# A change to a kernel

A Trainium2 kernel in raw Bass. Each change is traced through the code before it is run; then its result is given, and at the end why.

## The inputs

From the reference program:

~~~python
kernel_name = 'mk_adj_preln_d2_adj_r2_2b9f6e'
~~~

The reference program's inputs, by name, type and shape:

~~~text
x: float32 [3327, 256]
adj: float32 [3327, 3327]
L0_gnn_W_sa: float32 [256, 256]
L0_gnn_a_sa: float32 [1, 512]
L0_gnn_W_gcnb: float32 [256, 256]
L0_gnn_b_gcnb: float32 [256]
L0_gnn_Wa: float32 [1, 512]
L0_gnn_ba: float32 [1]
L0_gnn_Wb: float32 [1, 512]
L0_gnn_bb: float32 [1]
L1_gnn_W: float32 [256, 256]
L1_gnn_b: float32 [256]
~~~

## The kernel

This version passes the check below. Parts that the changes do not touch are left out, as marked.

~~~python
from contextlib import ExitStack
import concourse.bass as bass
from concourse import mybir
F32 = mybir.dt.float32
F16 = mybir.dt.float16
BF16 = mybir.dt.bfloat16
U32 = mybir.dt.uint32
ALU = mybir.AluOpType
ACT = mybir.ActivationFunctionType
P = 128
QUAD = 32
LN_EPS = 1e-5
SUM_EPS = 1e-5
SLOPE = 0.01
def gnn_kernel(nc, x, adj, W_sa, a_sa, W_g, b_g, Wa, ba, Wb, bb, W1, b1, out):
    N, D = x.shape
    PAIRS = -(-N // (2 * P))
    TILES = 2 * PAIRS
    QN = TILES * QUAD
    HALVES = D // P
    LAST = PAIRS - 1
    RING = 8
    LAG = 6
    ONE, G0, T0, HIW = D, D + 2, 2 * D + 2, 2 * D + 4
    LOW = 2 * D + 2
    GROUPS = [(0, 2), (2, 4), (4, 8), (8, PAIRS)]
    BATCHES = [(0, 1), (1, 2), (2, 3), (3, 4), (4, 5), (5, 7), (7, 9), (9, PAIRS)]
    CHUNKS = [(0, 6), (6, PAIRS)]
    SPREAD = [(1, 7), (7, PAIRS)]
    NC = len(CHUNKS)
    ORDER = [LAST - 1, LAST] + list(range(LAST - 1))
    def chunk_of(u):
        return [c for c, (a, b) in enumerate(CHUNKS) if a <= u < b][0]
    def batch_of(i):
        return [n for n, (a, b) in enumerate(BATCHES) if a <= i < b][0]
    def group_of(i):
        return [g for g, (a, b) in enumerate(GROUPS) if a <= i < b][0]
    with ExitStack() as ctx:
        def sb(name, shape, dt=F32):
            return ctx.enter_context(nc.sbuf_tensor(name, shape, dt))
        def ps(name, banks=1):
            return ctx.enter_context(nc.psum_tensor(name, [P, banks * 512], F32))
        def sem(name):
            return ctx.enter_context(nc.semaphore(name))
        sl_store = nc.dram_tensor("sl_store", [PAIRS, 2 * P], F32, kind="Internal").ap()
        adjT_store = nc.dram_tensor("adjT_store", [PAIRS, P, PAIRS * 256], U32, kind="Internal").ap()
        xs = sb("xs", [P, TILES, D])
        HI = sb("HI", [P, TILES, HIW], F16)
        LO = sb("LO", [P, TILES, LOW], F16)
        HI1 = sb("HI1", [P, TILES, D], F16)
        LO1 = sb("LO1", [P, TILES, D], F16)
        stage = sb("stage", [P, 2, 4, QN], BF16)
        adjT = [sb(f"adjT{k}", [P, PAIRS, 2, P, 2], BF16) for k in range(2)]
        Z = sb("Z", [P, RING, 2, 2 * P])
        E2 = sb("E2", [P, RING, 2, 2 * P], BF16)
        srw = sb("srw", [P, TILES, 6])
        sr99 = sb("sr99", [P, TILES])
        sr01 = sb("sr01", [P, TILES])
        el = sb("el", [P, TILES])
        bst = sb("bst", [P, 2, 2, 6])
        mv = sb("mv", [P, PAIRS, 2, 2])
        ve = sb("ve", [P, PAIRS, 2])
        rstd = sb("rstd", [P, PAIRS, 2])
        nmr = sb("nmr", [P, PAIRS, 2])
        unused = sb("unused", [P, 1])
        halfs = sb("halfs", [P, PAIRS, 2])
        epss = sb("epss", [P, PAIRS, 2])
        hf = sb("hf", [P, 2, 2, D])
        hTh = sb("hTh", [P, 2, HALVES, 2 * P], F16)
        hTl = sb("hTl", [P, 2, HALVES, 2 * P], F16)
        ident = sb("ident", [P, P])
        w6 = sb("w6", [P, 6, HALVES])
        w6rest = sb("w6rest", [P, 6, HALVES])
        w6s = sb("w6s", [P, HALVES, 18], BF16)
        scored = sb("scored", [P, 2, 6])
        bias6 = sb("bias6", [P, 6])
        wrows = sb("wrows", [8, P])
        ones = sb("ones", [P, P])
        diag = sb("diag", [P, 2, P])
        bgrep = sb("bgrep", [P, D])
        b1rep = sb("b1rep", [P, D])
        wabs = sb("wabs", [P, 4])
        wmax0 = sb("wmax0", [P, 4])
        wmax = sb("wmax", [P, 4])
        winv = sb("winv", [P, 4])
        wh = sb("wh", [P, HALVES, 2 * D], F16)
        wl = sb("wl", [P, HALVES, 2 * D], F16)
        w1h = sb("w1h", [P, HALVES, D], F16)
        w1l = sb("w1l", [P, HALVES, D], F16)
        degs = sb("degs", [P, TILES])
        degm = sb("degm", [P, TILES])
        drp = sb("drp", [P, TILES])
        drw = sb("drw", [P, TILES])
        selfw = sb("selfw", [P, TILES])
        tcol = sb("tcol", [P, 2, 2])
        ssum = sb("ssum", [P, 2])
        rs = sb("rs", [P, 2])
        rsg = sb("rsg", [P, 2])
        zg = sb("zg", [P, 2, 2])
        eg = sb("eg", [P, 2, 2])
        eg1 = sb("eg1", [P, 2, 2])
        gate = sb("gate", [P, 2, 2])
        gscale = sb("gscale", [P, 2, 2])
        ub = sb("ub", [P, 2, D])
        wm = sb("wm", [P, 2, D])
        wx = sb("wx", [P, 2, D])
        late = sb("late", [P, 8, D])
        wsg = [late[:, 0:2], late[:, 2:4]]
        w1 = late[:, 4:6]
        arep = late[:, 6:8].rearrange("p k d -> p (k d)")
        hp = late[:, 0:2]
        hpw = late[:, 2:4]
        osb = [late[:, 4:6], late[:, 6:8]]
        prod = [wm[:, 0], wm[:, 1], wx[:, 0], wx[:, 1]]
        wdiag = ub[:].rearrange("p e d -> p (e d)").bitcast(BF16)[:, 0:4 * P].rearrange("p (k n) -> p k n", k=4)
        ones16 = ones[:].bitcast(BF16).rearrange("p (n w) -> p n w", w=2)[:, :, 1]
        slw = LO1[:].rearrange("p (m e) d -> p m (e d)", e=2).bitcast(F32)
        adj1 = [adjT[1][:], adjT[0][:],
                stage[:].rearrange("p e b q -> p (e b q)").rearrange("p (u e i v) -> p u e i v", u=PAIRS, e=2, v=2)]
        accE = ps("accE", 2)
        accA = [ps("accA0", 2), ps("accA1", 2)]
        tp = ps("tp")
        pw = ps("pw")
        dn = accA[1]
        def bank(t, e):
            return t[:, 512 * e:512 * e + 512]
# ... lines 127 to 154 left out
        hf_ok = sem("hf_ok")
        hT_ps = sem("hT_ps")
        hTh_ok = sem("hTh_ok")
        hTl_ok = sem("hTl_ok")
        proj = sem("proj")
        srw_ok = sem("srw_ok")
# ... lines 161 to 166 left out
        el_ok = sem("el_ok")
        dn_ps = sem("dn_ps")
        hi_ok = sem("hi_ok")
        lo_ok = sem("lo_ok")
# ... lines 171 to 186 left out
        unit_done = sem("unit_done")
        a_done = sem("a_done")
        zg_ok = sem("zg_ok")
        eg_ok = sem("eg_ok")
        gate_c = sem("gate_c")
        gate_ok = sem("gate_ok")
        gscale_ok = sem("gscale_ok")
        ub_ok = sem("ub_ok")
        bg_ok = sem("bg_ok")
        rs_c = sem("rs_c")
        rs_ok = sem("rs_ok")
        rsg_ok = sem("rsg_ok")
        wm_ok = sem("wm_ok")
        wx_ok = sem("wx_ok")
        half_ok = sem("half_ok")
        x1_ok = sem("x1_ok")
        hf1_ok = sem("hf1_ok")
        hT1_ps = sem("hT1_ps")
        hT1h_ok = sem("hT1h_ok")
        hT1l_ok = sem("hT1l_ok")
        dn1_ps = sem("dn1_ps")
        hi1_ok = sem("hi1_ok")
        lo1_ok = sem("lo1_ok")
        adj_ld = [[sem(f"adj_ld{c}_{b}") for b in range(3)] for c in range(NC)]
        part_done = [sem(f"part_done{c}") for c in range(NC)]
        hp_ok = sem("hp_ok")
        hpw_c = sem("hpw_c")
        hpw_ok = sem("hpw_ok")
        bgb_ok = sem("bgb_ok")
        tcol_ok = sem("tcol_ok")
        degm_ok = sem("degm_ok")
        drp_ok = sem("drp_ok")
        drw_ok = sem("drw_ok")
        selfw_ok = sem("selfw_ok")
        tile_done = sem("tile_done")
        y_ok = sem("y_ok")
        o_ok = sem("o_ok")
        o_out = [sem("o_out0"), sem("o_out1")]
        def load_x(engine, g, quadrants=range(4)):
            u0, u1 = GROUPS[g]
            for b in quadrants:
                full = u1 if (b < 3 or u1 < PAIRS) else PAIRS - 1
                src = bass.AP(x.tensor, (QN * b + 64 * u0) * D, [[2 * D, QUAD], [64 * D, full - u0], [1, 2 * D]])
                dst = xs[32 * b:32 * b + 32, 2 * u0:2 * full, :].rearrange("p (u v) d -> p u (v d)", v=2)
# ... lines 231 to 238 left out
        def x_count(g):
            return 16 * (4 if g < len(GROUPS) - 1 else 6)
        def adj_count(m, c):
            return 16 * (4 * (m + 1) if m < LAST else 4 * LAST + 12)
        def out_count(k, b):
            return 16 * sum({LAST: 3, LAST - 2: 2}.get(ORDER[j], 1) for j in range(k + 1) if j % 2 == b)
        block = ctx.enter_context(nc.Block())
        @block.sync
        def _(sp):
            load_x(sp, 0, (0, 1))
            sp.dma_start(wsg[0], W_sa.rearrange("(h p) o -> p h o", p=P)).then_inc(wsg_in, 16)
            for k, w in enumerate((ba, bb)):
                sp.dma_start(bias6[:, 1 + k:2 + k], bass.AP(w.tensor, 0, [[0, P], [1, 1]])).then_inc(bias_in, 16)
            sp.dma_start(w1, W1.rearrange("(h p) o -> p h o", p=P)).then_inc(w1_in, 16)
            sp.wait_ge(wsg_in, 32)
            sp.wait_ge(pads, 2)
            load_x(sp, 1)
            load_x(sp, 2)
            load_x(sp, 3)
            def spread_left(g):
                a, b = SPREAD[g]
                sp.wait_ge(srw_ok, b)
                sp.dma_start(bass.AP(sl_store.tensor, 2 * P * a, [[1, P], [P, 2 * (b - a)]]), srw[:, 2 * a:2 * b, 3],
                             allow_slow_non_contiguous=True).then_inc(sl_out[g], 16)
                sp.wait_ge(sl_out[g], 16)
                sp.dma_start(slw[:, a:b], bass.AP(sl_store.tensor, 2 * P * a, [[0, P], [2 * P, b - a], [1, 2 * P]])
                             ).then_inc(sl_in[g], 16)
            def keep_adj(m):
                sp.wait_ge(tr_ok, NC * (m + 1))
                sp.dma_start(adjT_store[m], adjT[m % 2][:].rearrange("p u e i v -> p (u e i v)").bitcast(U32)
                             ).then_inc(stored[m % 2], 16)
            sp.dma_start(bgrep[:], bass.AP(b_g.tensor, 0, [[0, P], [1, D]])).then_inc(rep_in, 16)
            sp.dma_start(b1rep[:], bass.AP(b1.tensor, 0, [[0, P], [1, D]])).then_inc(rep_in, 16)
            sp.wait_ge(adj_in[1], adj_count(1, 1))
            spread_left(0)
            keep_adj(0)
            spread_left(1)
            for m in range(1, LAST - 1):
                keep_adj(m)
            for b in range(2):
                sp.wait_ge(stored[b], 16 * len(range(b, LAST - 1, 2)))
            sp.wait_ge(tr_ok, NC * PAIRS)
            for k in range(2, PAIRS):
                for c, (u0, u1) in enumerate(CHUNKS):
                    if k >= 3:
                        sp.wait_ge(part_done[c], k - 2)
                    dst = adj1[k % 3][:, u0:u1].rearrange("p u e i v -> p (u e i v)").bitcast(U32)
                    sp.dma_start(dst, adjT_store[ORDER[k], :, 256 * u0:256 * u1]).then_inc(adj_ld[c][k % 3], 16)
        @block.gpsimd
        def _(pool):
            pool.memset(ident[:], 0.0).then_inc(id0, 1)
            pool.memset(ones[:], 1.0).then_inc(consts, 1)
            pool.memset(halfs[:], -0.5).then_inc(consts, 1)
            pool.memset(epss[:], LN_EPS).then_inc(consts, 1)
            pool.memset(HI[:, :, ONE:G0], 1.0).then_inc(consts, 1)
            pool.wait_ge(id0, 1)
            pool.affine_select(out=ident[:], in_=ident[:], compare_op=ALU.not_equal, fill=1.0, base=0,
                               pattern=[[-1, P]], channel_multiplier=1).then_inc(consts, 1)
            def load_adj(m, c):
                u0, u1 = CHUNKS[c]
                if m >= 1:
# ... lines 300 to 303 left out
                for b in range(4):
                    w0, w1_ = 64 * u0, min(64 * u1, QN if b < 3 else QN - 1)
                    base = m * 64 * N + QN * b + w0
                    if m < LAST:
# ... lines 308 to 314 left out
            def inv_stds(n):
                a, b = BATCHES[n]
                pool.wait_ge(stats, b)
                pool.tensor_tensor(ve[:, a:b], mv[:, a:b, :, 1], epss[:, 0:b - a], ALU.add).then_inc(vplus, 1)
                pool.wait_ge(vplus, n + 1)
                pool.tensor_tensor(rstd[:, a:b], ve[:, a:b], halfs[:, 0:b - a], ALU.pow).then_inc(rstd_ok, 1)
            def score_parts(i):
                pool.wait_ge(srw_ok, i + 1)
                tiles = slice(2 * i, 2 * i + 2)
                pool.tensor_scalar(sr99[:, tiles], srw[:, tiles, 0], 1.0 - SLOPE, None, ALU.mult).then_inc(sr99_ok, 1)
                pool.tensor_scalar(sr01[:, tiles], srw[:, tiles, 0], -SLOPE, None, ALU.mult).then_inc(sr99_ok, 1)
            def gate_columns(i):
# ... lines 327 to 335 left out
                pool.tensor_tensor(LO[:, tiles, 2 * D:LOW], tcol[:], HI[:, tiles, T0:HIW],
                                   ALU.subtract).then_inc(tc_ok, 1)
            def score_weight_parts():
                pool.wait_ge(wprep, 2 * HALVES)
                pool.wait_ge(w6_ok, 2)
                part = [w6s[:, :, 6 * j:6 * j + 6].rearrange("p h k -> p k h") for j in range(3)]
                pool.tensor_copy(part[0], w6[:]).then_inc(w6s_ok, 1)
                pool.wait_ge(w6s_ok, 1)
                pool.tensor_tensor(w6rest[:], w6[:], part[0], ALU.subtract).then_inc(w6r_ok, 1)
                pool.wait_ge(w6r_ok, 1)
                pool.tensor_copy(part[1], w6rest[:]).then_inc(w6s_ok, 1)
                pool.wait_ge(w6s_ok, 2)
                pool.tensor_tensor(part[2], w6rest[:], part[1], ALU.subtract).then_inc(w6s_ok, 1)
            pool.wait_ge(consts, 5)
            inv_stds(0)
# ... lines 351 to 366 left out
            def with_bias(m):
                pool.wait_ge(gate_ok, m + 1)
                if m == 0:
                    pool.wait_ge(rep_in, 32)
                else:
                    pool.wait_ge(wx_ok, m)
                for e in range(2):
# ... lines 374 to 378 left out
            def residual(m):
                pool.wait_ge(wx_ok, m + 1)
                pool.tensor_scalar(wx[:], wx[:], 0.5, 0.5, ALU.mult, ALU.add).then_inc(half_ok, 1)
                pool.wait_ge(half_ok, m + 1)
                tiles = slice(2 * m, 2 * m + 2)
                pool.tensor_tensor(xs[:, tiles], xs[:, tiles], wx[:], ALU.add).then_inc(x1_ok, 1)
            def inv_std1(m):
                pool.wait_ge(stats1, m + 1)
                pool.tensor_tensor(ve[:, m], mv[:, m, :, 1], epss[:, 0], ALU.add).then_inc(vplus1, 1)
                pool.wait_ge(vplus1, m + 1)
                pool.tensor_tensor(rstd[:, m], ve[:, m], halfs[:, 0], ALU.pow).then_inc(rstd1_ok, 1)
# ... lines 390 to 421 left out
        def _(act):
# ... lines 423 to 429 left out
            def norm(i):
                act.wait_ge(x_in[group_of(i)], x_count(group_of(i)))
                act.wait_ge(nmr_ok, batch_of(i) + 1)
                if i >= 2:
                    act.wait_ge(hT_ps, i - 1)
                for e in range(2):
                    act.activation(hf[:, i % 2, e], xs[:, 2 * i + e], ACT.Relu, bias=nmr[:, i, e:e + 1],
                                   scale=rstd[:, i, e:e + 1]).then_inc(hf_ok, 1)
            def turned(i):
                act.wait_ge(hT_ps, i + 1)
                if i >= 2:
                    act.wait_ge(dn_ps, 2 * i - 2)
                act.activation(hTh[:, i % 2].rearrange("p h n -> p (h n)"), tp[:], ACT.Copy).then_inc(hTh_ok, 1)
            def first_weights(k):
                act.wait_ge(winv_ok, 1 if k < 2 else 2)
                src = wsg[k] if k < 2 else w1
                dst = wh[:, :, k * D:(k + 1) * D] if k < 2 else w1h[:]
                act.activation(dst, src, ACT.Copy, scale=winv[:, (0, 1, 3)[k]:(0, 1, 3)[k] + 1]).then_inc(whi_ok, 1)
            def first_halves(i):
                src = dn[:].rearrange("p (e k d) -> p e k d", e=2, k=2)
                for e in range(2):
                    act.wait_ge(dn_ps, 2 * i + e + 1)
                    dst = bass.AP(HI[:].tensor, (2 * i + e) * HIW, [[TILES * HIW, P], [G0, 2], [1, D]])
                    act.activation(dst, src[:, e], ACT.Copy).then_inc(hi_ok, 1)
            def left_first():
                act.wait_ge(wide, 1)
                act.activation(slw[:, 0], bank(accE, 1)[:, 0:2 * P], ACT.Copy).then_inc(left_ok, 1)
            def leaky(m, u):
                n = m * PAIRS + u
                if n == 0:
                    act.wait_ge(left_ok, 1)
                if u == 0 and m in [a for a, _ in SPREAD]:
                    act.wait_ge(sl_in[[a for a, _ in SPREAD].index(m)], 16)
                if m == 0:
# ... lines 464 to 471 left out
            def expo(m, u):
                n = m * PAIRS + u
                act.wait_ge(pl_ok, n + 1)
                for v in range(2):
                    t = 2 * u + v
                    ins = act.activation(Z[:, n % RING, v], Z[:, n % RING, v], ACT.Exp, bias=sr01[:, t:t + 1],
                                         scale=-1.0)
                ins.then_inc(exp_ok, 1)
            def gate_exp(m):
                act.wait_ge(zg_ok, m + 1)
                act.activation(eg[:], zg[:], ACT.Exp, scale=-1.0).then_inc(eg_ok, 1)
            def gated_b(m):
                act.wait_ge(gscale_ok, m + 1)
                if m >= 1:
                    act.wait_ge(bg_ok, m)
                act.activation(degs[:, 2 * m:2 * m + 2], accA[m % 2][:].rearrange("p (e n) -> p e n", e=2)[:, :, 0],
                               ACT.Copy)
                for e in range(2):
                    act.activation(ub[:, e], bank(accA[m % 2], e)[:, 2:D + 2], ACT.Copy,
                                   scale=gscale[:, e, 1:2]).then_inc(ub_ok, 1)
            def half_tanh(m):
                act.wait_ge(wm_ok, 2 * m + 2)
                if m >= 1:
                    act.wait_ge(x1_ok, m)
                act.activation(wx[:], wm[:], ACT.Tanh, scale=0.5).then_inc(wx_ok, 1)
            def norm1(m):
                act.wait_ge(x1_ok, m + 1)
                act.wait_ge(nmr1_ok, m + 1)
                act.wait_ge(hT1_ps, m) if m else act.wait_ge(hT_ps, PAIRS)
                for e in range(2):
                    act.activation(hf[:, 0, e], xs[:, 2 * m + e], ACT.Relu, bias=nmr[:, m, e:e + 1],
                                   scale=rstd[:, m, e:e + 1]).then_inc(hf1_ok, 1)
            def turned1(m):
                act.wait_ge(hT1_ps, m + 1)
                act.wait_ge(dn1_ps, m) if m else act.wait_ge(dn_ps, 2 * PAIRS)
                act.activation(hTh[:, 0].rearrange("p h n -> p (h n)"), tp[:], ACT.Copy).then_inc(hT1h_ok, 1)
            def first_halves1(m):
                act.wait_ge(dn1_ps, m + 1)
                act.activation(HI1[:, 2 * m:2 * m + 2, :], pw[:].rearrange("p (e d) -> p e d", e=2),
                               ACT.Copy).then_inc(hi1_ok, 1)
            norm(0)
            turned(0)
            first_weights(0)
            first_weights(1)
            norm(1)
            for s in range(PAIRS + 5):
                if s == 0:
                    first_halves(0)
                if s + 1 < PAIRS:
                    turned(s + 1)
                if s + 2 < PAIRS:
                    norm(s + 2)
                if 0 <= s - 4 < PAIRS:
                    expo(0, s - 4)
                if 0 < s < PAIRS:
                    first_halves(s)
                if s == 1:
                    left_first()
                if 0 <= s - 3 < PAIRS:
                    leaky(0, s - 3)
                if s == 9:
                    first_weights(2)
            act.wait_ge(srw_ok, PAIRS)
            act.activation(el[:], srw[:, :, 3], ACT.Exp, scale=SLOPE).then_inc(el_ok, 1)
            gate_exp(0)
            gated_b(0)
            for m in range(1, PAIRS):
                for u in range(PAIRS + 1):
                    if u == 1 and m >= 2:
                        norm1(m - 2)
                    if u == 6 and m >= 3:
                        first_halves1(m - 3)
                    if u == 7:
                        half_tanh(m - 1)
                    if u == 9:
                        gate_exp(m)
                        if m >= 2:
                            turned1(m - 2)
                    if u == 12:
                        gated_b(m)
                    if u < PAIRS:
                        leaky(m, u)
                    if u >= 1:
                        expo(m, u - 1)
            norm1(LAST - 1)
            first_halves1(LAST - 2)
            half_tanh(LAST)
            turned1(LAST - 1)
            first_halves1(LAST - 1)
            norm1(LAST)
            turned1(LAST)
            first_halves1(LAST)
            def store_out(k):
                m = ORDER[k]
                if k == LAST:
                    for e in range(2):
                        act.wait_ge(o_ok, k + 1 + e)
                        dst = bass.AP(out.tensor, (m * 64 + e) * D, [[QN * D, 4], [2 * D, QUAD], [1, D]])
                        act.dma_start(dst, osb[k % 2][:, e]).then_inc(o_out[k % 2], 16)
                    return
                act.wait_ge(o_ok, k + 1)
                if m < LAST:
                    dst = bass.AP(out.tensor, m * (64 * D), [[QN * D, 4], [2 * D, QUAD], [1, 2 * D]])
                    act.dma_start(dst, osb[k % 2].rearrange("p e d -> p (e d)")).then_inc(o_out[k % 2], 16)
                    return
                dst = bass.AP(out.tensor, m * (64 * D), [[QN * D, 3], [2 * D, QUAD], [1, 2 * D]])
                act.dma_start(dst, osb[k % 2][0:96].rearrange("p e d -> p (e d)")).then_inc(o_out[k % 2], 16)
                dst = bass.AP(out.tensor, (3 * QN + 64 * m) * D, [[2 * D, QUAD - 1], [1, 2 * D]])
                act.dma_start(dst, osb[k % 2][96:P - 1].rearrange("p e d -> p (e d)")).then_inc(o_out[k % 2], 16)
                dst = bass.AP(out.tensor, (N - 1) * D, [[D, 1], [1, D]])
                act.dma_start(dst, osb[k % 2][P - 1:P, 0]).then_inc(o_out[k % 2], 16)
# ... lines 583 to 587 left out
        def _(pe):
            def transposes(dst, src):
                for h in range(HALVES):
                    for e in range(2):
                        ins = pe.transpose(dst[:, (2 * h + e) * P:(2 * h + e + 1) * P],
                                           src[:, e, h * P:(h + 1) * P], ident[:])
                return ins
            def turn(i):
                pe.wait_ge(hf_ok, 2 * i + 2)
                if i >= 1:
                    pe.wait_ge(hTl_ok, i)
                transposes(tp, hf[:, i % 2]).then_inc(hT_ps, 1)
            def keep_busy(n):
                for _ in range(n):
                    pe.matmul(accA[0][:, 0:2 * P], ones[:].bitcast(BF16)[:, 0:P], ones[:].bitcast(BF16), start=True,
                              stop=True)
            def turn_weights():
                pe.wait_ge(wrows_in, 32)
                pe.transpose(pw[:, 0:8], wrows[:], ident[0:8, 0:8]).then_inc(wturn, 1)
            def project(i):
                if i == 0:
                    pe.wait_ge(w6s_ok, 3)
                pe.wait_ge(hTl_ok, i + 1)
                if i >= 1:
                    pe.wait_ge(srw_ok, i)
                for e in range(2):
                    for h in range(HALVES):
                        rows = slice(e * P, (e + 1) * P)
                        pe.matmul(pw[:, 18 * e:18 * e + 18], hTh[:, i % 2, h, rows], w6s[:, h], start=(h == 0),
                                  stop=False)
                        ins = pe.matmul(pw[:, 18 * e:18 * e + 12], hTl[:, i % 2, h, rows], w6s[:, h, 0:12],
                                        start=False, stop=(h == HALVES - 1))
                ins.then_inc(proj, 1)
            def widen_first():
                pe.wait_ge(diag_ok, 1)
                pe.matmul(bank(accE, 1)[:, 0:2 * P], ones[:], diag[:].rearrange("p e n -> p (e n)"), start=True,
                          stop=True).then_inc(wide, 1)
            def dense(i):
                if i == 0:
                    pe.wait_ge(wlo_ok, 2)
                pe.wait_ge(hTl_ok, i + 1)
                for e in range(2):
                    if i >= 1:
                        pe.wait_ge(lo_ok, 2 * i - 1 + e)
                    rows = slice(e * P, (e + 1) * P)
                    for h in range(HALVES):
                        pe.matmul(bank(dn, e), hTh[:, i % 2, h, rows], wh[:, h], start=(h == 0), stop=False)
                        pe.matmul(bank(dn, e), hTh[:, i % 2, h, rows], wl[:, h], start=False, stop=False)
                        ins = pe.matmul(bank(dn, e), hTl[:, i % 2, h, rows], wh[:, h], start=False,
                                        stop=(h == HALVES - 1))
                    ins.then_inc(dn_ps, 1)
            def spread_weights(k0, k1, n):
                pe.wait_ge(wdiag_ok, n)
                pe.matmul(accE[:, 0:(k1 - k0) * P], ones16, wdiag[:, k0:k1].rearrange("p k n -> p (k n)"),
                          start=True, stop=True).then_inc(wspread, 1)
            def neighbours(m, u):
                if u in [a for a, _ in CHUNKS]:
                    pe.wait_ge(tr_ok, NC * m + chunk_of(u) + 1)
                if u == 0 and m >= 2:
                    pe.wait_ge(ub_ok, 2 * (m - 1))
                if u == 0 and m == 1:
                    pe.wait_ge(lo_ok, 2 * PAIRS)
                if m == 0:
                    pe.wait_ge(lo_ok, 2 * u + 2)
                    pe.wait_ge(tc_ok, u + 1)
                for v in range(2):
                    t = 2 * u + v
                    for e in range(2):
                        w = adjT[m % 2][:, u, e, :, v]
                        dst = bank(accA[m % 2], e)
                        pe.matmul(dst[:, 0:D + 4], w, HI[:, t, ONE:HIW], start=(t == 0), stop=False)
                        ins = pe.matmul(dst[:, 2:D + 4], w, LO[:, t, D:LOW], start=False, stop=(t == TILES - 1))
                if u == LAST:
                    ins.then_inc(a_done, 1)
            def unit(m, u):
                n = m * PAIRS + u
                pe.wait_ge(e2_ok, n + 1)
                if n == 0:
                    pe.wait_ge(wmax_c, 3)
                    pe.wait_ge(left_ok, 1)
                if u == 0 and m >= 1:
                    pe.wait_ge(wm_ok, 2 * m)
                if m == 0:
                    pe.wait_ge(lo_ok, 2 * u + 2)
                for v in range(2):
                    t = 2 * u + v
                    for e in range(2):
                        zhi = Z[:, n % RING, v, e * P:(e + 1) * P].bitcast(BF16).rearrange(
                            "p (i w) -> p i w", w=2)[:, :, 1]
                        zlo = E2[:, n % RING, v, e * P:(e + 1) * P]
                        dst = bank(accE, e)
                        pe.matmul(dst[:, 0:D + 1], zhi, HI[:, t, 0:D + 1], start=(t == 0), stop=False)
                        pe.matmul(dst[:, 0:D], zhi, LO[:, t, 0:D], start=False, stop=False)
                        ins = pe.matmul(dst[:, 0:D + 1], zlo, HI[:, t, 0:D + 1], start=False,
                                        stop=(t == TILES - 1))
                ins.then_inc(unit_done, 1)
            def turn1(m):
                pe.wait_ge(hf1_ok, 2 * m + 2)
                pe.wait_ge(hT1l_ok, m) if m else pe.wait_ge(hTl_ok, PAIRS)
                transposes(tp, hf[:, 0]).then_inc(hT1_ps, 1)
            def dense1(m):
                if m == 0:
                    pe.wait_ge(wlo_ok, 3)
                    pe.wait_ge(srw_ok, PAIRS)
                else:
                    pe.wait_ge(lo1_ok, m)
                pe.wait_ge(hT1l_ok, m + 1)
                for e in range(2):
                    rows = slice(e * P, (e + 1) * P)
                    dst = pw[:, e * D:(e + 1) * D]
                    for h in range(HALVES):
                        pe.matmul(dst, hTh[:, 0, h, rows], w1h[:, h], start=(h == 0), stop=False)
                        pe.matmul(dst, hTh[:, 0, h, rows], w1l[:, h], start=False, stop=False)
                        ins = pe.matmul(dst, hTl[:, 0, h, rows], w1h[:, h], start=False, stop=(h == HALVES - 1))
                ins.then_inc(dn1_ps, 1)
            SETS = [accA[1], accA[0], accE]
            def pooled(k, u):
                m = ORDER[k]
                if u == 0:
                    if k == 0:
                        pe.wait_ge(ub_ok, 2 * LAST)
                    elif k == 1:
                        pe.wait_ge(ub_ok, 2 * PAIRS)
                    elif k == 2:
                        pe.wait_ge(wm_ok, 2 * PAIRS)
                    else:
                        pe.wait_ge(y_ok, 2 * (k - 2))
                if k >= 2 and u in [a for a, _ in CHUNKS]:
                    pe.wait_ge(adj_ld[chunk_of(u)][k % 3], 16 * ((k - 2) // 3 + 1))
                if k < 3:
                    pe.wait_ge(lo1_ok, u + 1)
                for v in range(2):
                    t = 2 * u + v
                    for e in range(2):
                        w = adj1[k % 3][:, u, e, :, v]
                        dst = bank(SETS[k % 3], e)[:, 0:D]
                        pe.matmul(dst, w, HI1[:, t, :], start=(t == 0), stop=False)
                        ins = pe.matmul(dst, w, LO1[:, t, :], start=False, stop=(t == TILES - 1))
                if u + 1 in [b for _, b in CHUNKS]:
                    ins.then_inc(part_done[chunk_of(u)], 1)
            def pooled_tile(k, e):
                if e == 0:
                    pe.wait_ge(y_ok, 2 * (k - 2))
                for u in range(PAIRS):
                    if e == 0 and u in [a for a, _ in CHUNKS]:
                        pe.wait_ge(adj_ld[chunk_of(u)][k % 3], 16 * ((k - 2) // 3 + 1))
                    for v in range(2):
# ... lines 735 to 764 left out
                if s + 1 < PAIRS:
                    project(s + 1)
            for u in range(PAIRS - 4, PAIRS):
                neighbours(0, u)
                unit(0, u - 1)
            unit(0, LAST)
            for u in range(PAIRS):
                neighbours(1, u)
            for m in range(1, LAST):
                for u in range(PAIRS):
                    unit(m, u)
                    if u >= LAG:
                        neighbours(m + 1, u - LAG)
                    if m >= 2 and u == 11:
                        dense1(m - 2)
                for u in range(PAIRS - LAG, PAIRS):
                    neighbours(m + 1, u)
                turn1(m - 1)
            for u in range(PAIRS):
                unit(LAST, u)
                if u >= 4:
                    pooled(0, u - 4)
                if u == 11:
                    dense1(LAST - 2)
            pooled(0, 9)
            turn1(LAST - 1)
            for u in range(4):
                pooled(1, u)
            dense1(LAST - 1)
            for u in range(4, 10):
                pooled(1, u)
            for u in range(2):
                pooled(2, u)
            turn1(LAST)
            for u in range(2, 5):
                pooled(2, u)
            dense1(LAST)
            for u in range(5, 8):
                pooled(2, u)
            for k in range(2):
                for u in range(10, PAIRS):
                    pooled(k, u)
            for u in range(8, PAIRS):
                pooled(2, u)
            for k in range(3, LAST):
                for u in range(PAIRS):
                    pooled(k, u)
            for e in range(2):
                pooled_tile(LAST, e)
        @block.vector
        def _(dve):
# ... lines 816 to 830 left out
            def minus_mean(n):
                a, b = BATCHES[n]
                dve.wait_ge(rstd_ok, n + 1)
                dve.scalar_tensor_tensor(out=nmr[:, a:b], in0=mv[:, a:b, :, 0], scalar=-1.0, in1=rstd[:, a:b],
                                         op0=ALU.mult, op1=ALU.mult).then_inc(nmr_ok, 1)
            def score_weights():
                dve.wait_ge(wsg_in, 32)
                dve.wait_ge(arep_in, 16)
                for h in range(HALVES):
                    for k, dst in enumerate((w6[:, 3, h:h + 1], w6[:, 0, h:h + 1])):
                        dve.tensor_tensor_reduce(out=prod[2 * h + k], in0=wsg[0][:, h, :],
                                                 in1=arep[:, k * D:(k + 1) * D], scale=1.0, scalar=0.0, op0=ALU.mult,
                                                 op1=ALU.add, accum_out=dst).then_inc(wprep, 1)
            def largest(k0, k1):
                for k in range(k0, k1):
                    src = [wsg[0].rearrange("p h d -> p (h d)"), wsg[1].rearrange("p h d -> p (h d)"),
                           w6[:, 4:6, :].rearrange("p k h -> p (k h)"), w1.rearrange("p h d -> p (h d)")][k]
                    dve.tensor_reduce(out=wabs[:, k:k + 1], in_=src, axis=mybir.AxisListType.X, op=ALU.max,
                                      apply_absolute_value=True).then_inc(wabs_ok, 1)
            def on_diagonal(k0, k1):
                dve.wait_ge(wabs_ok, k1)
                for k in range(k0, k1):
                    ins = dve.tensor_scalar(wdiag[:, k], ident[:], wabs[:, k:k + 1], None, ALU.mult)
                ins.then_inc(wdiag_ok, 1)
            def scales(k0, k1, done):
                dve.wait_ge(wspread, done)
                dve.tensor_reduce(out=wmax0[:, k0:k1],
                                  in_=accE[:, 0:(k1 - k0) * P].rearrange("p (k n) -> p k n", k=k1 - k0),
                                  axis=mybir.AxisListType.X, op=ALU.max).then_inc(wmax_c, 1)
                dve.wait_ge(wmax_c, 2 * done - 1)
                dve.tensor_scalar(wmax[:, k0:k1], wmax0[:, k0:k1], 1e-30, None, ALU.max).then_inc(wmax_c, 1)
                dve.wait_ge(wmax_c, 2 * done)
                dve.reciprocal(winv[:, k0:k1], wmax[:, k0:k1]).then_inc(winv_ok, 1)
            def second_weights(k):
                dve.wait_ge(whi_ok, k + 1)
                dve.wait_ge(winv_ok, 1 if k < 2 else 2)
                src = wsg[k] if k < 2 else w1
                hi = wh[:, :, k * D:(k + 1) * D] if k < 2 else w1h[:]
                lo = wl[:, :, k * D:(k + 1) * D] if k < 2 else w1l[:]
                col = (0, 1, 3)[k]
                dve.scalar_tensor_tensor(out=lo, in0=src, scalar=winv[:, col:col + 1], in1=hi, op0=ALU.mult,
                                         op1=ALU.subtract).then_inc(wlo_ok, 1)
            def turned_second(i):
                dve.wait_ge(hTh_ok, i + 1)
                dve.tensor_tensor(hTl[:, i % 2].rearrange("p h n -> p (h n)"), tp[:],
                                  hTh[:, i % 2].rearrange("p h n -> p (h n)"), ALU.subtract).then_inc(hTl_ok, 1)
            def take_scores(i):
                dve.wait_ge(proj, i + 1)
# ... lines 879 to 886 left out
            def diagonal_first():
                dve.wait_ge(srw_ok, 1)
                for e in range(2):
                    ins = dve.tensor_scalar(diag[:, e], ident[:], srw[:, e, 3:4], None, ALU.mult)
                ins.then_inc(diag_ok, 1)
            def second_halves(i):
                for e in range(2):
                    dve.wait_ge(hi_ok, 2 * i + e + 1)
                    first = bass.AP(HI[:].tensor, (2 * i + e) * HIW, [[TILES * HIW, P], [G0, 2], [1, D]])
                    dve.tensor_tensor(LO[:, 2 * i + e, 0:2 * D].rearrange("p (k d) -> p k d", k=2),
                                      bank(dn, e).rearrange("p (k d) -> p k d", k=2), first,
                                      ALU.subtract).then_inc(lo_ok, 1)
            def turn_adj(m, c):
                u0, u1 = CHUNKS[c]
                dve.wait_ge(adj_in[c], adj_count(m, c))
                if m >= 2:
                    if m == 2:
                        dve.wait_ge(unit_done, u1)
                    else:
                        dve.wait_ge(a_done, m - 1)
                    dve.wait_ge(mask_ok, (m - 2) * PAIRS + u1)
                    dve.wait_ge(stored[m % 2], 16 * (m // 2))
                for e in range(2):
                    src = stage[:, e].bitcast(U32).rearrange("p b (u r) -> p b u r", r=QUAD)[:, :, u0:u1]
                    dst = adjT[m % 2][:, u0:u1, e].rearrange("p u (b c) v -> p b u (c v)", b=4).bitcast(U32)
                    ins = dve.transpose(dst, src)
                ins.then_inc(tr_ok, 1)
            def mask(m, u):
                n = m * PAIRS + u
                dve.wait_ge(exp_ok, n + 1)
                dve.wait_ge(tr_ok, NC * m + chunk_of(u) + 1)
                rows = adjT[m % 2][:, u].rearrange("p e i v -> p v (e i)")
                dve.tensor_tensor(Z[:, n % RING], rows, Z[:, n % RING], ALU.mult).then_inc(mask_ok, 1)
            def split(m, u):
                n = m * PAIRS + u
                dve.wait_ge(mask_ok, n + 1)
                hi = Z[:, n % RING].bitcast(BF16).rearrange("p v (i w) -> p v i w", w=2)[:, :, :, 1]
                dve.tensor_tensor(E2[:, n % RING], Z[:, n % RING], hi, ALU.subtract).then_inc(e2_ok, 1)
            def gate_args(m):
                dve.wait_ge(a_done, m + 1)
                for e in range(2):
                    ins = dve.scalar_tensor_tensor(out=zg[:, e], in0=bank(accA[m % 2], e)[:, D + 2:D + 4],
                                                   scalar=wmax[:, 2:3], in1=srw[:, 2 * m + e, 1:3], op0=ALU.mult,
                                                   op1=ALU.add)
                ins.then_inc(zg_ok, 1)
            def gates(m):
                dve.wait_ge(eg_ok, m + 1)
                dve.tensor_scalar(eg1[:], eg[:], 1.0, None, ALU.add).then_inc(gate_c, 1)
                dve.wait_ge(gate_c, m + 1)
                if m >= 1:
                    dve.wait_ge(ub_ok, 2 * m)
                    dve.wait_ge(bg_ok, m)
                dve.reciprocal(gate[:], eg1[:]).then_inc(gate_ok, 1)
                dve.wait_ge(gate_ok, m + 1)
                dve.tensor_tensor(gscale[:], gate[:], bass.AP(wmax[:].tensor, 0, [[4, P], [0, 2], [1, 2]]),
                                  ALU.mult).then_inc(gscale_ok, 1)
            def row_sums(m):
                if m == 0:
                    dve.wait_ge(el_ok, 1)
                dve.wait_ge(unit_done, (m + 1) * PAIRS)
                for e in range(2):
                    ins = dve.scalar_tensor_tensor(out=ssum[:, e:e + 1], in0=el[:, 2 * m + e:2 * m + e + 1],
                                                   scalar=SUM_EPS, in1=bank(accE, e)[:, D:D + 1], op0=ALU.mult,
                                                   op1=ALU.add)
                ins.then_inc(rs_c, 1)
                dve.wait_ge(rs_c, m + 1)
                dve.reciprocal(rs[:], ssum[:]).then_inc(rs_ok, 1)
                dve.wait_ge(rs_ok, m + 1)
                dve.tensor_tensor(rsg[:], rs[:], gscale[:, :, 0], ALU.mult).then_inc(rsg_ok, 1)
                dve.wait_ge(rsg_ok, m + 1)
                dve.wait_ge(bg_ok, m + 1)
                for e in range(2):
                    dve.scalar_tensor_tensor(out=wm[:, e], in0=bank(accE, e)[:, 0:D], scalar=rsg[:, e:e + 1],
                                             in1=wm[:, e], op0=ALU.mult, op1=ALU.add).then_inc(wm_ok, 1)
            def row_stats1(m):
                dve.wait_ge(x1_ok, m + 1)
                for e in range(2):
                    ins = dve.bn_stats(bst[:, 0, e], xs[:, 2 * m + e])
                ins.then_inc(bnr1, 1)
                dve.wait_ge(bnr1, m + 1)
                for e in range(2):
                    ins = dve.bn_aggr(mv[:, m, e], bst[:, 0, e])
                ins.then_inc(stats1, 1)
            def minus_mean1(m):
                dve.wait_ge(rstd1_ok, m + 1)
                dve.scalar_tensor_tensor(out=nmr[:, m], in0=mv[:, m, :, 0], scalar=-1.0, in1=rstd[:, m],
                                         op0=ALU.mult, op1=ALU.mult).then_inc(nmr1_ok, 1)
            def turned_second1(m):
                dve.wait_ge(hT1h_ok, m + 1)
                dve.tensor_tensor(hTl[:, 0].rearrange("p h n -> p (h n)"), tp[:],
                                  hTh[:, 0].rearrange("p h n -> p (h n)"), ALU.subtract).then_inc(hT1l_ok, 1)
            def second_halves1(m):
                dve.wait_ge(hi1_ok, m + 1)
                dve.tensor_tensor(LO1[:, 2 * m:2 * m + 2, :], pw[:].rearrange("p (e d) -> p e d", e=2),
                                  HI1[:, 2 * m:2 * m + 2, :], ALU.subtract).then_inc(lo1_ok, 1)
            def gate_weights():
                dve.wait_ge(wturn, 1)
                rows = pw[:, 0:8].rearrange("p (k r) -> p k r", k=2)
                dve.tensor_copy(w6[:, 4:6, :], rows[:, :, 0:2]).then_inc(w6_ok, 1)
                dve.tensor_copy(w6[:, 1:3, :], rows[:, :, 2:4]).then_inc(w6_ok, 1)
                dve.wait_ge(w6_ok, 2)
            row_stats(0)
            row_stats(1)
            dve.wait_ge(wsg_in, 32)
            largest(0, 1)
            minus_mean(0)
            largest(1, 2)
            on_diagonal(0, 2)
# ... lines 995 to 1028 left out
                    minus_mean(5)
                if s == 10:
                    second_weights(2)
                if s in turns:
                    turn_adj(*turns[s])
                if 0 <= s - 4 < PAIRS:
                    mask(0, s - 4)
                    split(0, s - 4)
            turn_adj(2, 0)
            gate_args(0)
            gates(0)
            for m in range(1, PAIRS):
                for u in range(PAIRS):
                    if u == 4:
                        row_sums(m - 1)
                        if m == 1:
                            turn_adj(2, 1)
                    if u == 6:
                        gate_args(m)
                    if u == 7 and m >= 3:
                        second_halves1(m - 3)
                    if u == 8 and m + 2 < PAIRS:
                        turn_adj(m + 2, 0)
                    if u == 9:
                        gates(m)
                    if u == 10:
                        row_stats1(m - 1)
                        if m >= 2:
                            turned_second1(m - 2)
                    if u == 12:
                        minus_mean1(m - 1)
                    mask(m, u)
                    split(m, u)
                if m + 2 < PAIRS:
                    turn_adj(m + 2, 1)
            row_sums(LAST)
            second_halves1(LAST - 2)
            turned_second1(LAST - 1)
            row_stats1(LAST)
            second_halves1(LAST - 1)
            minus_mean1(LAST)
            turned_second1(LAST)
            second_halves1(LAST)
            def degrees():
                dve.wait_ge(ub_ok, 2 * PAIRS)
                dve.tensor_scalar(degm[:], degs[:], 1.0, None, ALU.max).then_inc(degm_ok, 1)
                dve.wait_ge(degm_ok, 1)
                dve.reciprocal(drp[:], degm[:]).then_inc(drp_ok, 1)
                dve.wait_ge(drp_ok, 1)
                dve.tensor_scalar(drw[:], drp[:], wmax[:, 3:4], None, ALU.mult).then_inc(drw_ok, 1)
                dve.tensor_scalar(selfw[:], drp[:], 1.0, wmax[:, 3:4], ALU.add, ALU.mult).then_inc(selfw_ok, 1)
                dve.wait_ge(drw_ok, 1)
            def pooled_out(k, e):
                t = 2 * ORDER[k] + e
                dve.scalar_tensor_tensor(out=[wx, wm][k % 2][:, e], in0=bank([accA[1], accA[0], accE][k % 3], e)[:, 0:D],
                                         scalar=drw[:, t:t + 1], in1=hpw[:, e], op0=ALU.mult,
                                         op1=ALU.add).then_inc(y_ok, 1)
            def output(k):
                m = ORDER[k]
# ... lines 1088 to 1113 left out
_INS = ['x', 'adj', 'L0_gnn_W_sa', 'L0_gnn_a_sa', 'L0_gnn_W_gcnb', 'L0_gnn_b_gcnb', 'L0_gnn_Wa', 'L0_gnn_ba',
        'L0_gnn_Wb', 'L0_gnn_bb', 'L1_gnn_W', 'L1_gnn_b']
def kernel(**inputs):
# ... lines 1117 to 1122 left out
    for name in _INS:
        a = _np.ascontiguousarray(inputs[name])
        arrays[f"in_{name}_dram"] = a
        args.append(nc.dram_tensor(f"in_{name}_dram", a.shape, _mybir.dt.from_np(a.dtype), kind="ExternalInput").ap())
    shape = inputs['x'].shape
    args.append(nc.dram_tensor("out_0_dram", shape, _mybir.dt.float32, kind="ExternalOutput").ap())
# ... lines 1129 to 1132 left out
~~~

## The check

Each version is built for the chip and then run in the instruction-level simulator with its race detector on. The run must end, and the outputs must be finite and agree with the reference within bounds. A version can fail by a data race, a semaphore race, a deadlock, NaN or inf, wrong values, a read of memory that it has not written, or a refusal by the build. The simulator fills memory that was never written with NaN and refuses most reads of bytes that still belong to an earlier tile. The race detector takes semaphore waits and drains, with what follows from them, as order. Queue order serves between TensorE's matmuls and transposes, except in the row-tile case below; on another engine it does not order a compute instruction's write after an earlier compute instruction's read, whatever the distance. It also counts as data races, when nothing orders them, two engines on one PSUM bank and 32-partition quadrant, reads included; two matmuls from different row tiles of one tiling mode into one bank and quadrant; and two Pool instructions in which different Q7 cores both read or both write the same 16 partitions, the cores being counted from each operand's start partition. A wait on an engine's compute instruction covers its earlier compute instructions. Most reads of SBUF or PSUM bytes last written under another tensor's name are refused, padding included.

## Change 1, to the kernel above

~~~diff
--- before.py
+++ after.py
@@ -66,8 +66,8 @@
         halfs = sb("halfs", [P, PAIRS, 2])
         epss = sb("epss", [P, PAIRS, 2])
         hf = sb("hf", [P, 2, 2, D])
-        hTh = sb("hTh", [P, 2, HALVES, 2 * P], F16)
-        hTl = sb("hTl", [P, 2, HALVES, 2 * P], F16)
+        hTx = sb("hTx", [P, 2, 2, HALVES, 2 * P], F16)
+        hfx = sb("hfx", [P, 2, HALVES, 2, P], F16)
         ident = sb("ident", [P, P])
         w6 = sb("w6", [P, 6, HALVES])
         w6rest = sb("w6rest", [P, 6, HALVES])
@@ -105,6 +105,7 @@
         wm = sb("wm", [P, 2, D])
         wx = sb("wx", [P, 2, D])
         late = sb("late", [P, 8, D])
+        hTh, hTl = hTx[:, :, 0], hTx[:, :, 1]
         wsg = [late[:, 0:2], late[:, 2:4]]
         w1 = late[:, 4:6]
         arep = late[:, 6:8].rearrange("p k d -> p (k d)")
@@ -201,9 +202,9 @@
         half_ok = sem("half_ok")
         x1_ok = sem("x1_ok")
         hf1_ok = sem("hf1_ok")
-        hT1_ps = sem("hT1_ps")
-        hT1h_ok = sem("hT1h_ok")
-        hT1l_ok = sem("hT1l_ok")
+        hf1h_ok = sem("hf1h_ok")
+        hf1l_ok = sem("hf1l_ok")
+        hT1_in = sem("hT1_in")
         dn1_ps = sem("dn1_ps")
         hi1_ok = sem("hi1_ok")
         lo1_ok = sem("lo1_ok")
@@ -273,12 +274,25 @@
             spread_left(0)
             keep_adj(0)
             spread_left(1)
+            def turn_rows1(m):
+                sp.wait_ge(hf1l_ok, m + 1)
+                if m >= 1:
+                    sp.wait_ge(dn1_ps, m)
+                sp.dma_start_transpose(hTx[:, 0].rearrange("p a h (e i) -> p (a h e) i", e=2),
+                                       hfx[:].rearrange("p a h e d -> p (a h e d)")).then_inc(hT1_in, 16)
             for m in range(1, LAST - 1):
                 keep_adj(m)
+                if m >= 2:
+                    turn_rows1(m - 2)
+            for m in range(LAST - 1, LAST + 1):
+                turn_rows1(m - 2)
             for b in range(2):
                 sp.wait_ge(stored[b], 16 * len(range(b, LAST - 1, 2)))
             sp.wait_ge(tr_ok, NC * PAIRS)
             for k in range(2, PAIRS):
+                if k == 3:
+                    turn_rows1(LAST - 1)
+                    turn_rows1(LAST)
                 for c, (u0, u1) in enumerate(CHUNKS):
                     if k >= 3:
                         sp.wait_ge(part_done[c], k - 2)
@@ -497,14 +511,16 @@
             def norm1(m):
                 act.wait_ge(x1_ok, m + 1)
                 act.wait_ge(nmr1_ok, m + 1)
-                act.wait_ge(hT1_ps, m) if m else act.wait_ge(hT_ps, PAIRS)
+                act.wait_ge(hf1l_ok, m) if m else act.wait_ge(hT_ps, PAIRS)
                 for e in range(2):
                     act.activation(hf[:, 0, e], xs[:, 2 * m + e], ACT.Relu, bias=nmr[:, m, e:e + 1],
                                    scale=rstd[:, m, e:e + 1]).then_inc(hf1_ok, 1)
-            def turned1(m):
-                act.wait_ge(hT1_ps, m + 1)
-                act.wait_ge(dn1_ps, m) if m else act.wait_ge(dn_ps, 2 * PAIRS)
-                act.activation(hTh[:, 0].rearrange("p h n -> p (h n)"), tp[:], ACT.Copy).then_inc(hT1h_ok, 1)
+            def rounded1(m):
+                act.wait_ge(hf1_ok, 2 * m + 2)
+                if m >= 1:
+                    act.wait_ge(hT1_in, 16 * m)
+                act.activation(hfx[:, 0].rearrange("p h e d -> p e h d"),
+                               hf[:, 0].rearrange("p e (h d) -> p e h d", h=HALVES), ACT.Copy).then_inc(hf1h_ok, 1)
             def first_halves1(m):
                 act.wait_ge(dn1_ps, m + 1)
                 act.activation(HI1[:, 2 * m:2 * m + 2, :], pw[:].rearrange("p (e d) -> p e d", e=2),
@@ -539,14 +555,14 @@
                 for u in range(PAIRS + 1):
                     if u == 1 and m >= 2:
                         norm1(m - 2)
+                    if u == 2 and m >= 2:
+                        rounded1(m - 2)
                     if u == 6 and m >= 3:
                         first_halves1(m - 3)
                     if u == 7:
                         half_tanh(m - 1)
                     if u == 9:
                         gate_exp(m)
-                        if m >= 2:
-                            turned1(m - 2)
                     if u == 12:
                         gated_b(m)
                     if u < PAIRS:
@@ -554,12 +570,12 @@
                     if u >= 1:
                         expo(m, u - 1)
             norm1(LAST - 1)
+            rounded1(LAST - 1)
             first_halves1(LAST - 2)
             half_tanh(LAST)
-            turned1(LAST - 1)
             first_halves1(LAST - 1)
             norm1(LAST)
-            turned1(LAST)
+            rounded1(LAST)
             first_halves1(LAST)
             def store_out(k):
                 m = ORDER[k]
@@ -681,17 +697,13 @@
                         ins = pe.matmul(dst[:, 0:D + 1], zlo, HI[:, t, 0:D + 1], start=False,
                                         stop=(t == TILES - 1))
                 ins.then_inc(unit_done, 1)
-            def turn1(m):
-                pe.wait_ge(hf1_ok, 2 * m + 2)
-                pe.wait_ge(hT1l_ok, m) if m else pe.wait_ge(hTl_ok, PAIRS)
-                transposes(tp, hf[:, 0]).then_inc(hT1_ps, 1)
             def dense1(m):
                 if m == 0:
                     pe.wait_ge(wlo_ok, 3)
                     pe.wait_ge(srw_ok, PAIRS)
                 else:
                     pe.wait_ge(lo1_ok, m)
-                pe.wait_ge(hT1l_ok, m + 1)
+                pe.wait_ge(hT1_in, 16 * (m + 1))
                 for e in range(2):
                     rows = slice(e * P, (e + 1) * P)
                     dst = pw[:, e * D:(e + 1) * D]
@@ -779,7 +791,6 @@
                         dense1(m - 2)
                 for u in range(PAIRS - LAG, PAIRS):
                     neighbours(m + 1, u)
-                turn1(m - 1)
             for u in range(PAIRS):
                 unit(LAST, u)
                 if u >= 4:
@@ -787,7 +798,6 @@
                 if u == 11:
                     dense1(LAST - 2)
             pooled(0, 9)
-            turn1(LAST - 1)
             for u in range(4):
                 pooled(1, u)
             dense1(LAST - 1)
@@ -795,7 +805,6 @@
                 pooled(1, u)
             for u in range(2):
                 pooled(2, u)
-            turn1(LAST)
             for u in range(2, 5):
                 pooled(2, u)
             dense1(LAST)
@@ -971,10 +980,11 @@
                 dve.wait_ge(rstd1_ok, m + 1)
                 dve.scalar_tensor_tensor(out=nmr[:, m], in0=mv[:, m, :, 0], scalar=-1.0, in1=rstd[:, m],
                                          op0=ALU.mult, op1=ALU.mult).then_inc(nmr1_ok, 1)
-            def turned_second1(m):
-                dve.wait_ge(hT1h_ok, m + 1)
-                dve.tensor_tensor(hTl[:, 0].rearrange("p h n -> p (h n)"), tp[:],
-                                  hTh[:, 0].rearrange("p h n -> p (h n)"), ALU.subtract).then_inc(hT1l_ok, 1)
+            def rounded_second1(m):
+                dve.wait_ge(hf1h_ok, m + 1)
+                dve.tensor_tensor(hfx[:, 1].rearrange("p h e d -> p e h d"),
+                                  hf[:, 0].rearrange("p e (h d) -> p e h d", h=HALVES),
+                                  hfx[:, 0].rearrange("p h e d -> p e h d"), ALU.subtract).then_inc(hf1l_ok, 1)
             def second_halves1(m):
                 dve.wait_ge(hi1_ok, m + 1)
                 dve.tensor_tensor(LO1[:, 2 * m:2 * m + 2, :], pw[:].rearrange("p (e d) -> p e d", e=2),
@@ -1043,6 +1053,8 @@
                         row_sums(m - 1)
                         if m == 1:
                             turn_adj(2, 1)
+                    if u == 5 and m >= 2:
+                        rounded_second1(m - 2)
                     if u == 6:
                         gate_args(m)
                     if u == 7 and m >= 3:
@@ -1053,8 +1065,6 @@
                         gates(m)
                     if u == 10:
                         row_stats1(m - 1)
-                        if m >= 2:
-                            turned_second1(m - 2)
                     if u == 12:
                         minus_mean1(m - 1)
                     mask(m, u)
@@ -1062,12 +1072,12 @@
                 if m + 2 < PAIRS:
                     turn_adj(m + 2, 1)
             row_sums(LAST)
+            rounded_second1(LAST - 1)
             second_halves1(LAST - 2)
-            turned_second1(LAST - 1)
             row_stats1(LAST)
             second_halves1(LAST - 1)
             minus_mean1(LAST)
-            turned_second1(LAST)
+            rounded_second1(LAST)
             second_halves1(LAST)
             def degrees():
                 dve.wait_ge(ub_ok, 2 * PAIRS)
~~~

### Trace

1. The diff, in order.
 - `hTh`, `hTl` (2048 B per partition each) become views of `hTx` (4096 B). `hfx` (2048 B) is new.
 - Semaphores `hT1_ps`, `hT1h_ok`, `hT1l_ok` go; `hf1h_ok`, `hf1l_ok`, `hT1_in` come.
 - SP gains `turn_rows1`, a DMA transpose of `hfx` into `hTx[:, 0]`, placed among the `keep_adj` calls and at `k == 3`.
 - ACT: `norm1` waits on `hf1l_ok`; `turned1` becomes `rounded1` (`hf` to `hfx[:, 0]`), at u == 2 and in the tail.
 - PE: `turn1` and its calls go; `dense1` waits on `hT1_in`.
 - DVE: `turned_second1` becomes `rounded_second1` (`hfx[:, 1]`), at u == 5 and in the tail.

2. Sizes. `tp` holds 2·HALVES blocks of 128 in 512 columns, so D = 256 and HALVES = 2. The PE tail runs `pooled(0, 0..9)` and then `range(10, PAIRS)`; the u == 12 hooks need PAIRS >= 13. Does `hfx` fit? Per pair: xs 2048, HI 2064, LO 2056, HI1 1024, LO1 1024, stage 1024, adjT 2048, together 11288. For 13 pairs that is 146744. Z and E2 24576, late 8192, hf 4096, hTh/hTl 4096, ident+ones 1024, diag+bgrep+b1rep 3072, wh+wl+w1h+w1l 6144, ub+wm+wx 6144, wrows 512: 57856. The small tensors (srw 624, sr99/sr01/el 312, bst 96, mv 208, five of 104, degree tensors 520, others 428) make 2708. The old total is 207308 and the new one 209356, against about 208 KiB. About 3500 B remain, above the padding of some sixty tensors to 32 B. Fourteen pairs would have overflowed already, so PAIRS = 13, LAST = 12. It fits.

3. Layout. Does the transposed tile have the old meaning? `hfx[i, a, h, e, d]` is part a of `hf[i, e, 128h+d]`. Input is [128, 1024], output [128, 8, 128] with block (a h e). Output strides are a 512, h 256, e 128, which merge. If column c goes to partition c % 128, block c // 128, then `hTx[d, 0, a, h, 128e+i]` receives that value. Old `transposes` put block (2h+e) at the same place, with `hTh` as a = 0 and `hTl` as a = 1. The views `hTx[:, :, 0]` and `[:, :, 1]` match. The Trainium skill does not say how the builder's call orders blocks wider than 128; this block order is the natural reading.

4. Legality. The Trainium skill's DMA page asks of a transpose: HWDGE, SBUF destination, 2-byte dtype, partitions a multiple of 16, 32-byte alignment, no accumulate. SP, F16, 128 partitions and SBUF satisfy the visible ones. Alignment rests on the allocator; `unused` is 4 B, so it depends on padding that no line prints, and stays a small risk. All transposes come from SP, so no second transposing stream exists, and the page says ordinary DMAs beside one need nothing. `rounded_second1` has three free dimensions, SBUF operands all starting at partition 0; the fp32/F16 mix is like the old subtraction.

5. First trip, `turn_rows1(0)`: it has no `dn1_ps` wait, yet slot 0 was last used by pass 0 pair 12 (even). Could the DMA overwrite `hTx[:, 0]` while `dense(12)` or `project(12)` reads? It waits `hf1l_ok` >= 1, from DVE at m = 2, u = 5. DVE had earlier run `row_sums(0)`, which waits `unit_done` >= 13. `unit(0, 12)` follows every project and dense on PE, and waits `lo_ok` >= 26. A wait on a compute instruction covers the earlier compute instructions of its engine, so PE reads are ordered; `turned_second(12)` is reached through `hTl_ok`, which `dense(12)` waits for. No race here.

6. `hfx` reuse. `rounded1(m)` waits `hT1_in` >= 16m, so transpose m-1 has landed; that DMA was issued after `hf1l_ok` >= m, so DVE's read of `hfx[:, 0]` is done too. `rounded_second1(m)` follows `hf1h_ok` >= m+1 and so inherits the landed transpose before writing `hfx[:, 1]`. Every byte of both halves is written before the DMA reads them. At most one transpose is in flight, so each multiple of 16 on `hT1_in` has one meaning.

7. `hf[:, 0]`. `norm1(m)` waits `hf1l_ok` >= m; that DVE instruction waited for `rounded1(m-1)`, so both readers are ordered. For m = 0, `hT_ps` >= 13 covers the last PE read. `hf1_ok` >= 2m+2 orders ACT's own read after write; DVE gets it through `hf1h_ok`.

8. `hTx[:, 0]` for m >= 1: SP waits `dn1_ps` >= m, the end of `dense1(m-1)`. `dense1(m)` waits `hT1_in` >= 16(m+1). Removed `hT1l_ok` waits guarded only `tp` and `hTl`; `pw` keeps `lo1_ok` and `srw_ok`. `bst` reuse goes through `stats1`, Pool and `rstd1_ok`, untouched.

9. Deadlock in the steady part: SP blocks inside `turn_rows1` before a `keep_adj` that DVE needs? DVE at m = 3, u = 8 runs `turn_adj(5, 0)` and needs `stored[1]` >= 32, from `keep_adj(3)`, behind `turn_rows1(0)`. That needs `hf1l_ok` 1, from m = 2, u = 5: already issued. Middle, m = 7: `keep_adj(7)` is behind `turn_rows1(4)`, which needs `hf1l_ok` 5 (DVE m = 6, u = 5) and `dn1_ps` 4 (`dense1(3)`, PE m = 5). Both are earlier. PE at m = 7, u = 11 needs `hT1_in` 96, from `turn_rows1(5)`: `hf1l_ok` 6 at DVE m = 7, u = 5, whose `hf1h_ok` 6 comes from ACT u = 2. ACT there needs `hT1_in` 80, whose transpose needs `hf1l_ok` 5 and `dn1_ps` 4. No cycle.

10. Tail. SP does 9 and 10 before the stored waits: `turn_rows1(10)` needs `hf1l_ok` 11 (DVE m = 12, u = 5) and `dn1_ps` 10 (PE m = 11). Then k = 2 loads issue without a `part_done` wait. `turn_rows1(11)` needs `hf1l_ok` 12: ACT `norm1(11)` and `rounded1(11)` precede `first_halves1(10)`, and DVE does `rounded_second1(11)` right after `row_sums(12)`. `dn1_ps` 11 is `dense1(10)` at unit(12, 11). PE runs `pooled(1, 0..3)`, then `dense1(11)`, needing `lo1_ok` 11 and `hT1_in` 192: met. ACT `first_halves1(11)`, DVE `second_halves1(11)`, `minus_mean1(12)`, then `norm1(12)`, `rounded1(12)`, `rounded_second1(12)`, `turn_rows1(12)`. `pooled(2, 0..4)` needs the k = 2 load, issued before the transposes. `dense1(12)` gets `hT1_in` 208. The k = 3 load waits after that, and nothing before `dense1(12)` needs it. It drains.

11. Values. High is F16 of `hf`, low the F16 remainder, as before; rounding before instead of after an exact move gives the same parts. Parts of the left-out `output` and `take_scores` use no changed semaphore in the printed lines.

12. Weighing: no fault found. The riskiest access is the DMA write of `hTx[:, 0]` at m = 0, closed by `dve.wait_ge(unit_done, (m + 1) * PAIRS)` ahead of `hf1l_ok`. What remains is builder acceptance of the transpose form, its alignment and block order. The forecast is a pass.

Verdict before the run: it passes the check (chance of passing: 80 in 100).

### Result

The version passed the check. It also gave the right result on a Trainium2 chip.

## Why change 1 passed

A near version deadlocked:

~~~text
DeadlockException: Deadlock detected!
simulate(): machine quiescent with 49 timeline(s) still parked — deadlock:
  core 0 I-150: parked on SemWait { wait: SyncWait { sync_type: semaphore, id: 197, ant_name: Some("part_done1"), wait_mode: sem_ge_imm, wait_value: Some(1), wait_reg: None }, receive_overhead_ns: 0 }
  core 0 I-2284: parked on SemWait { wait: SyncWait { sync_type: semaphore, id: 187, ant_name: Some("dn1_ps"), wait_mode: sem_ge_imm, wait_value: Some(13), wait_reg: None }, receive_overhead_ns: 8 }
[cut]
~~~

From that version to this one:

~~~diff
--- before.py
+++ after.py
@@ -291,6 +291,7 @@
             sp.wait_ge(tr_ok, NC * PAIRS)
             for k in range(2, PAIRS):
-                if k in (3, 4):
-                    turn_rows1(LAST - 4 + k)
+                if k == 3:
+                    turn_rows1(LAST - 1)
+                    turn_rows1(LAST)
                 for c, (u0, u1) in enumerate(CHUNKS):
                     if k >= 3:
~~~

The placement of the last two transposes on SP is the weakest point. The `u == 12` hooks need at least 13 pairs and the byte count allows no more, so PAIRS = 13 and LAST = 12.

The k = 3 load of chunk 1 waits `sp.wait_ge(part_done[c], k - 2)`, so `part_done1` >= 1. That increment comes from `pooled(0, 12)`, which PE runs in `for u in range(10, PAIRS)`, after `dense1(LAST)`. `dense1(12)` waits `pe.wait_ge(hT1_in, 16 * (m + 1))`, 208, which needs all thirteen transposes.

This version issues `turn_rows1(LAST)` under `if k == 3:`, before that wait. Its own needs come earlier: `hf1l_ok` 13, and `dn1_ps` 12 from `dense1(11)`. The `pooled(2, u)` calls ahead of `dense1(12)` use only the k = 2 load, already issued.

The near version put `turn_rows1(12)` at k = 4, behind the k = 3 loads. SP waited for `part_done1`, PE for the thirteenth transpose, and that transpose for SP. The message shows `part_done1` at 1 and `dn1_ps` at 13 never reached; the second waiter is likely `first_halves1(12)` on ACT. The PE wait is not in the uncut lines. The rule comes from the code: SP passes its waits in program order, and this order closed a cycle. The passing version also ran correctly on the chip.

The trace in hindsight. The forecast was right. Step 10 decided it: both transposes come before the k = 3 waits, and nothing before `dense1(12)` needs that load. It did not say that `part_done[1]` depends on `pooled(0, 12)` after `dense1(12)`, and step 12 named another access as the riskiest.

Step 8 is false in "guarded only `tp` and `hTl`": the wait in `dense1` also ordered its reads of `hTh`, written by `turned1` before `turned_second1`. `hT1_in` now covers both parts.

Step 3 guessed the block order and step 4 the alignment; the correct chip result settles both for this layout. Step 11 touched the left-out `output` and `take_scores`. The byte sums recount to 209356 and the semaphore values hold.

To carry over. When a DMA with its own waits is inserted into an in-order issuing queue, follow every wait placed ahead of it to its producer, and check that the producer's engine does not first need that DMA. Do this in particular at the tail, where a consumer loop such as `pooled(0, u)` is split around the dependent work.
